# A change to a kernel

A Trainium2 kernel in raw Bass. Each change is traced through the code before it is run; then its result is given, and at the end why.

## The inputs

From the reference program:

~~~python
kernel_name = 'mk_gnn_resnorm_d2_gnn_r32_dc1c50'
~~~

The reference program's inputs, by name, type and shape:

~~~text
x: float32 [3125, 64]
src: int32 [103125]
dst: int32 [103125]
edge_type_32: int32 [103125]
L0_gnn_W: float32 [64, 64]
L0_gnn_b: float32 [64]
L1_gnn_basis: float32 [30, 64, 64]
L1_gnn_coeff: float32 [32, 30]
L1_gnn_self_weight: float32 [64, 64]
L1_gnn_bias: float32 [64]
~~~

## The kernel

This version passes the check below. Parts that the changes do not touch are left out, as marked.

~~~python
from contextlib import ExitStack
import concourse.bass as bass
from concourse import mybir
N, D, E, R, B = 3125, 64, 103125, 32, 30
LO, HI = 125, 25
P = 128
J = 4
GE = J * P
NG = -(-E // GE)
C = -(-NG // P)
GP = C * P
NPAIR = NG // 2
NQUAD = NG // 4
ONE = LO
W = 18
KW = W * HI
ND = N + 19
Q2 = 2
KW2 = Q2 * LO
ROUND = 12582912.0
FAR = -1048576.0
EPS = 1e-5
TOPVAL = 1024.0
TINY = 1e-30
HALVES = ((0, HI // 2 + 1), (HI // 2 + 1, HI))
RW = (R + 1) * D
KEYS, LOS, KEY2, ROWS = range(4)
def build(nc, x, src, dst, typ, w, b, basis, coeff, selfw, bias, out):
    fp32, i32 = mybir.dt.float32, mybir.dt.int32
    fp16 = mybir.dt.float16
    ALU, ACT, AX = mybir.AluOpType, mybir.ActivationFunctionType, mybir.AxisListType
    ctx = ExitStack()
    with ctx:
        def sb(name, shape, dt):
            return ctx.enter_context(nc.sbuf_tensor(name, shape, dt))
        def sem(name):
            return ctx.enter_context(nc.semaphore(name))
        rel_dram = nc.dram_tensor("rel_dram", (R, D, D), fp32, kind="Internal").ap()
        count_dram = nc.dram_tensor("count_dram", (HI, N), fp16, kind="Internal").ap()
        deg_dram = nc.dram_tensor("deg_dram", (N,), fp32, kind="Internal").ap()
        table = nc.dram_tensor("table", (N * R, D), fp32, kind="Internal").ap()
        adj = sb("adj", [P, HI, ND], fp16)
        adj_flat = adj[:, :, :].rearrange("p h n -> p (h n)")
        def inside(first_hi, words, dt=fp32):
            start = first_hi * ND
            return adj_flat[:, start:start + 2 * words].bitcast(dt)
        TM = C * GE
        TAIL = 12
        def tm(n, dt=fp32):
            start = 18 * ND + n * 2 * TM
            return adj_flat[:, start:start + 2 * TM].bitcast(dt)
# ... lines 52 to 54 left out
        LISTS = 18 * ND + 3 * 2 * TM
# ... lines 56 to 62 left out
        oh2 = inside(0, 2 * J * KW2).rearrange("p (s j k) -> p s j k", s=2, j=J)
        got = inside(13, 4 * J * D).rearrange("p (s j d) -> p s j d", s=4, j=J)
        acc = inside(4, (HI + Q2) * D)
        y = inside(7, HI * D).rearrange("p (h d) -> p h d", h=HI)
        iota_2 = inside(9, KW2)
        y2 = inside(10, HI * D).rearrange("p (h d) -> p h d", h=HI)
        u0 = sb("u0", [P, 2 * RW], fp16)
        split1 = u0[:, 0:HI * 2 * D].rearrange("p (h d) -> p h d", h=HI)
        xT = u0[0:D, 0:2 * J * P * 2].bitcast(fp32).rearrange("p (s n) -> p s n", s=2)
        rel16 = u0[:, :].rearrange("p (k n) -> p k n", k=2)
# ... lines 73 to 80 left out
        key2 = sb("key2", [P, J, GP], fp32)
        rows = sb("rows", [P, J, GP], fp32)
        prop = sb("prop", [P, HI, D], fp32)
        xs = sb("xs", [P, HI, D], fp32)
# ... lines 85 to 90 left out
        ident = sb("ident", [P, P], fp32)
        sm = sb("sm", [P, 6], fp32)
        sm2 = sb("sm2", [P, 6], fp32)
        tabl = sb("tabl", [D, GP], i32)
        bases, columns = tabl[0:1, :], tabl[32:33, :]
        cnts = sb("cnts", [1, 2], fp32)
        passes = sb("passes", [1, 2], i32)
        dinv = sb("dinv", [P, HI], fp32)
        dinv2 = sb("dinv2", [P, HI], fp32)
        rind = sb("rind", [P, HI], fp32)
        divisor = sb("divisor", [P, HI], fp32)
        deg = sb("deg", [P, HI], fp32)
# ... lines 103 to 110 left out
        top = sb("top", [P, 2], fp32)
# ... lines 112 to 117 left out
        idx = sb("idx", [P, 4, J], i32)
        count_part = split1[:, :, 0:HI]
# ... lines 120 to 124 left out
        ps = ctx.enter_context(nc.psum_tensor("ps", [P, 8, 512], fp32))
# ... lines 126 to 129 left out
        s_c0, s_ident, s_const, s_eid = (sem(n) for n in ("s_c0", "s_ident", "s_const", "s_eid"))
        s_head, s_wt, s_relps, s_relsb, s_xT, s_xTs, s_xw, s_xws = (sem(n) for n in ("s_head", "s_wt", "s_relps", "s_relsb", "s_xT", "s_xTs", "s_xw", "s_xws"))
        d_step = sem("d_step")
        s_keysF, s_keyT, s_keysb, s_rowT, s_rows, s_zero = (sem(n) for n in ("s_keysF", "s_keyT", "s_keysb", "s_rowT", "s_rows", "s_zero"))
        key_ready, win_done, win_free = (sem(n) for n in ("key_ready", "win_done", "win_free"))
        s_deg, s_prop, s_hop, s_hopfree, s_split2, s_var, s_std = (sem(n) for n in ("s_deg", "s_prop", "s_hop", "s_hopfree", "s_split2", "s_var", "s_std"))
        s_x1, s_x1ps, s_x1T, s_y, s_ysb, s_selfps, s_selfsb = (sem(n) for n in ("s_x1", "s_x1ps", "s_x1T", "s_y", "s_ysb", "s_selfps", "s_selfsb"))
        s_yout = [sem(f"s_yout{i}") for i in range(4)]
        s_adjfree, s_accz, slot_taken = sem("s_adjfree"), sem("s_accz"), sem("slot_taken")
        oh2_ready, msg_done, msg_free, idx_ready = (sem(n) for n in ("oh2_ready", "msg_done", "msg_free", "idx_ready"))
        s_got = [sem(f"s_got{i}") for i in range(4)]
        s_cnt, s_degp, lo_ready, s_away, s_lo1 = (sem(n) for n in ("s_cnt", "s_degp", "lo_ready", "s_away", "s_lo1"))
        s_id16, s_rel16, s_top, s_topT, s_onetop, s_scale = (sem(n) for n in ("s_id16", "s_rel16", "s_top", "s_topT", "s_onetop", "s_scale"))
        s_fd, s_fv, s_fs, s_fin, s_out = sem("s_fd"), sem("s_fv"), sem("s_fs"), sem("s_fin"), sem("s_out")
        block = ctx.enter_context(nc.Block())
        FULL = E // GE
        TOP = FULL - P
        LAST = E - FULL * GE
        @block.sync
        def _(sp):
            sp.wait_ge(s_pad, 3)
            for a, r, s in ((dst, raw[1], s_dst), (src, raw[0], s_src), (typ, raw[2], s_typ)):
                v = r.rearrange("p (c e) -> p c e", c=C)
                sp.dma_start(v[:, 0, :], a[0:P * GE].rearrange("(p e) -> p e", p=P)).then_inc(s, 16)
                sp.dma_start(v[0:TOP, 1, :], a[P * GE:FULL * GE].rearrange("(p e) -> p e", e=GE)).then_inc(s, 16)
                sp.dma_start(v[TOP:TOP + 1, 1, 0:LAST], a[FULL * GE:E].rearrange("(p e) -> p e", p=1)).then_inc(s, 16)
            sp.wait_ge(s_relsb, 8)
            sp.dma_start(rel_dram.rearrange("r i o -> r (i o)"), rel_sb[0:R, :]).then_inc(s_relw, 16)
            sp.wait_ge(s_relw, 16)
            sp.wait_ge(s_xw, 7)
            sp.dma_start(bvec, b[None, :].to_broadcast([P, D])).then_inc(s_bias, 16)
            sp.dma_start(biasvec, bias[None, :].to_broadcast([P, D])).then_inc(s_bias, 16)
            sp.wait_ge(s_prop, 1)
            sp.dma_start(count_dram[None, :, :], adj[ONE:ONE + 1, :, 0:N]).then_inc(s_cnt, 16)
            sp.wait_ge(s_cnt, 16)
            sp.dma_start(count_part[0:LO], count_dram.rearrange("h (p m) -> p h m", p=LO)).then_inc(s_cnt, 16)
            sp.wait_ge(s_degp, 1)
            sp.dma_start(deg_dram.rearrange("(p m) -> p m", p=LO), degp[0:LO, :]).then_inc(s_cnt, 16)
            sp.wait_ge(s_cnt, 48)
            sp.dma_start(degh, deg_dram.rearrange("(h l) -> h l", l=LO)).then_inc(s_cnt, 16)
            sp.wait_ge(s_deg, 1)
            for half in (relF[0:D], relF[D:2 * D]):
                sp.dma_start(half[:, 0:R * D].rearrange("i (r o) -> i r o", r=R), rel_dram.rearrange("r i o -> i r o")).then_inc(s_rel, 16)
                sp.dma_start(half[:, R * D:(R + 1) * D], selfw).then_inc(s_rel, 16)
            tv = table.rearrange("(n r) d -> n (r d)", r=R)
            for q in range(HI):
                for c in range(4):
                    sp.wait_ge(s_ysb, 4 * q + c + 1)
                    sp.dma_start(tv[q * LO:(q + 1) * LO, c * 512:(c + 1) * 512], stage[0:LO, c, :]).then_inc(s_yout[c], 16)
            for k, h in enumerate(HALVES):
                sp.wait_ge(s_fin, k + 1)
                sp.dma_start(out.rearrange("(h l) d -> l h d", l=LO)[:, h[0]:h[1], :], y[0:LO, h[0]:h[1], :]).then_inc(s_out, 16)
            sp.wait_ge(s_out, 32)
        @block.gpsimd
        def _(pool):
            pool.memset(raw[0], 0).then_inc(s_pad, 1)
            pool.memset(raw[1], N - 1).then_inc(s_pad, 1)
            pool.memset(raw[2], 0).then_inc(s_pad, 1)
            pool.memset(ident[:], 0.0).then_inc(s_c0, 1)
            pool.wait_ge(s_c0, 1)
            pool.affine_select(out=ident[:], in_=ident[:], compare_op=ALU.not_equal, fill=1.0, base=0,
                               pattern=[[-1, P]], channel_multiplier=1).then_inc(s_ident, 1)
            pool.iota(eid, [[1, GE]], base=P * GE - E, channel_multiplier=GE,
                      allow_small_or_imprecise_dtypes=True).then_inc(s_eid, 1)
            pool.iota(iota_k[:], [[1, KW]], base=0, channel_multiplier=0, allow_small_or_imprecise_dtypes=True).then_inc(s_const, 1)
            pool.memset(onesrow, 1.0).then_inc(s_c0, 1)
            pool.memset(ohl, 0.0).then_inc(s_c0, 1)
            pool.wait_ge(s_c0, 3)
            pool.memset(ohl[:, :, :, ONE:ONE + 1], 1.0).then_inc(s_lo1, 1)
            pool.nop().then_inc(s_const, 1)
            pool.memset(epsv[:], EPS).then_inc(s_const, 1)
            pool.memset(zero_first, 0.0).then_inc(s_zero, 1)
            pool.wait_ge(s_relw, 16)
            pool.memset(zero_weights, 0.0).then_inc(s_zero, 1)
            pool.wait_ge(s_keysF, 3)
            pool.memset(zero_raw, 0.0).then_inc(s_zero, 1)
            pool.memset(zero_rest, 0.0).then_inc(s_zero, 1)
            pool.wait_ge(s_keyT, 4)
            pool.memset(zero_lists[0], 0.0).then_inc(s_zero, 1)
            pool.wait_ge(s_rows, 1)
            m2 = pool.value_load(passes[0:1, 1:2], min_val=1, max_val=N)
            for c in range(4):
                pool.wait_ge(s_yout[c], 16 * HI)
            pool.iota(iota_2, [[1, KW2]], base=0, channel_multiplier=0, allow_small_or_imprecise_dtypes=True).then_inc(s_const, 1)
            with pool.Fori(0, m2) as v:
                def gather(g, s):
                    pool.wait_ge(idx_ready, v * NG + g + 1)
                    pool.sem_inc(slot_taken, 1)
                    for j in range(J):
                        pool.indirect_dma_start(got[:, s, j, :], None, table,
                                                bass.IndirectOffsetOnAxis(ap=idx[:, s, j:j + 1], axis=0)).then_inc(s_got[s], 16)
                with pool.Fori(0, NQUAD) as i:
                    for s in range(4):
                        gather(i * 4 + s, s)
                for s in range(2):
                    gather(NQUAD * 4 + s, s)
        @block.scalar
        def _(act):
            act.dma_start(wsb, w).then_inc(s_small, 16)
            act.dma_start(cfsb, coeff).then_inc(s_small, 16)
            act.dma_start(xs[0:LO, :, :], x.rearrange("(h l) d -> l h d", l=LO)).then_inc(s_x, 16)
            act.dma_start(basis_sb[0:B, :], basis.rearrange("b i o -> b (i o)")).then_inc(s_basis, 16)
            act.wait_ge(s_head, 2)
            act.copy(wt, ps[0:D, 0, 0:D]).then_inc(s_wt, 1)
            act.copy(cft, ps[0:B, 1, 0:R]).then_inc(s_wt, 1)
            for k in range(8):
                act.wait_ge(s_relps, k + 1)
                act.copy(rel_sb[0:R, k * 512:(k + 1) * 512], ps[0:R, 2 + k % 2, :]).then_inc(s_relsb, 1)
            def x_copy(k):
                n = min(4, HI - 4 * k)
                act.wait_ge(s_xT, k + 1)
                if k >= 2:
                    act.wait_ge(s_xw, k - 1)
                act.copy(xT[:, k % 2, 0:n * LO], ps[0:D, k % 2, 0:n * LO]).then_inc(s_xTs, 1)
            for k in range(7):
# ... lines 245 to 249 left out
                act.wait_ge(s_xw, k + 1)
                act.copy(prop[0:LO, 4 * k:4 * k + n, :], ps[0:LO, 6 + k % 2, 0:n * D].rearrange("p (n d) -> p n d", n=n)).then_inc(s_xws, 1)
            act.wait_ge(s_rows, 1)
            m1 = act.value_load(passes[0:1, 0:1], min_val=1, max_val=N)
            act.wait_ge(s_keysb, 4)
            act.wait_ge(s_const, 3)
            act.wait_ge(s_lo1, 1)
            act.sem_inc(lo_ready, 4)
            with act.Fori(0, m1) as v:
                def distance(g, s):
                    act.wait_ge(lo_ready, v * NG + g + 1)
                    for j in range(J):
                        last = act.activation(away4[:, s, j, :], iota_k[:, 0:LO], ACT.Abs, bias=los[:, j, bass.ds(g, 1)])
                    last.then_inc(s_away, 1)
                def one_hot(g, s):
                    act.wait_ge(s_away, v * NG + g + 1)
                    act.wait_ge(win_done, v * NG + g + 1)
                    act.activation(ohl[:, s, :, 0:LO], away4[:, s, :, :], ACT.Relu, scale=-1.0, bias=1.0).then_inc(lo_ready, 1)
# ... lines 268 to 272 left out
                distance(NG - 1, 1)
                one_hot(NG - 2, 0)
                one_hot(NG - 1, 1)
            act.wait_ge(s_var, 1)
            act.wait_ge(s_const, 3)
            act.activation(dinv[:], deg[:], ACT.Sqrt).then_inc(s_std, 1)
            def deviation(q):
                act.wait_ge(s_var, q + 2)
                act.activation(rstd[0:LO, q % 2:q % 2 + 1], mv[0:LO, 2 * (q % 2) + 1:2 * (q % 2) + 2], ACT.Sqrt, bias=epsv[0:LO, :]).then_inc(s_std, 1)
            deviation(0)
            for q in range(HI):
                act.wait_ge(s_x1ps, q + 1)
                act.copy(x1T[:, q % 2, 0:LO], ps16[:, 0:LO]).then_inc(s_x1T, 1)
                if q < HI - 1:
                    deviation(q + 1)
                for c in range(4):
                    act.wait_ge(s_y, 4 * q + c + 1)
                    if q >= 1:
                        act.wait_ge(s_yout[c], 16 * q)
                    act.activation(stage[0:LO, c, :], ps[0:LO, 3 + c, :], ACT.Copy, scale=scales[0:LO, 3:4]).then_inc(s_ysb, 1)
            act.wait_ge(s_rows, 1)
            m2 = act.value_load(passes[0:1, 1:2], min_val=1, max_val=N)
            with act.Fori(0, m2) as v:
                def number(g, s):
                    act.wait_ge(msg_done, v * NG + g + 1)
                    act.copy(idx[:, s, :], rows[:, :, bass.ds(g, 1)].rearrange("p j o -> p (j o)")).then_inc(idx_ready, 1)
                with act.Fori(0, NQUAD) as i:
                    for s in range(4):
                        number(i * 4 + s, s)
                for s in range(2):
                    number(NQUAD * 4 + s, s)
            def squares(k):
                h = HALVES[k]
                act.wait_ge(s_fv, k + 1)
                act.activation(y2[0:LO, h[0]:h[1], :], y[0:LO, h[0]:h[1], :], ACT.Square).then_inc(s_fs, 1)
            def deviations(k):
                g = var[0:LO, HALVES[k][0]:HALVES[k][1]]
                act.wait_ge(s_fv, 3 + k)
                act.activation(g, g, ACT.Sqrt, bias=epsv[0:LO, :], scale=1.0 / D).then_inc(s_fd, 1)
# ... lines 312 to 316 left out
        def _(pe):
# ... lines 318 to 328 left out
            def greatest(k):
                pe.wait_ge(s_top, k + 1)
                pe.transpose(ps[0:1, 2, 0:P], top[:, k:k + 1], ident[:]).then_inc(s_topT, 1)
                pe.wait_ge(s_onetop, k + 1)
                pe.matmul(ps[:, 2, 0:2], onesrow, one_top[0:1, 2 * k:2 * k + 2], start=True, stop=True).then_inc(s_topT, 1)
# ... lines 334 to 348 left out
            def x_transpose(k):
                n = min(4, HI - 4 * k)
                if k >= 2:
                    pe.wait_ge(s_xTs, k - 1)
                for m in range(n):
                    last = pe.transpose(ps[0:D, k % 2, m * LO:(m + 1) * LO], xs[0:LO, 4 * k + m, :], ident[0:LO, 0:LO])
                last.then_inc(s_xT, 1)
# ... lines 356 to 371 left out
            with pe.Fori(0, m1) as v:
                def window(g, s):
                    o = s % 2
                    pe.wait_ge(lo_ready, v * NG + g + 5)
                    pe.wait_ge(key_ready, v * NG + g + 1)
                    pe.wait_ge(win_free, v * NG + g + 1)
                    for j in range(J):
                        last = pe.matmul(ps[:, o, 0:KW], ohl[:, s, j, :], ohk[:, o, j, :], start=(j == 0), stop=(j == J - 1))
                    last.then_inc(win_done, 1)
                with pe.Fori(0, NQUAD) as i:
                    for s in range(4):
                        window(i * 4 + s, s)
                for s in range(2):
                    window(NQUAD * 4 + s, s)
            greatest(0)
            pe.wait_ge(s_scale, 1)
            pe.wait_ge(s_cnt, 64)
            pe.transpose(ps[0:LO, 2, 0:HI], degh, ident[0:HI, 0:HI]).then_inc(s_deg, 1)
            def hop(q, parts, n):
                if n >= 2:
                    pe.wait_ge(s_hopfree, n - 1)
                for h in range(HI):
                    last = pe.matmul(ps[0:LO, n % 2, 0:2 * D], adj[:, h, q * LO:(q + 1) * LO], parts[:, h, :], start=(h == 0), stop=(h == HI - 1))
                last.then_inc(s_hop, 1)
            pe.wait_ge(s_prop, 2)
            for q in range(HI):
                hop(q, split1, q)
                if q == 4:
                    greatest(1)
            pe.wait_ge(s_split2, HI)
            hop(0, split2, HI)
            hop(1, split2, HI + 1)
            for q in range(HI):
                if q == 0:
# ... lines 406 to 413 left out
                for c in range(4):
                    if q >= 1:
                        pe.wait_ge(s_ysb, 4 * (q - 1) + c + 1)
                    for k in range(2):
                        last = pe.matmul(ps[0:LO, 3 + c, :], x1T[:, q % 2, 0:LO], rel16[:, k, c * 512:(c + 1) * 512], start=(k == 0), stop=(k == 1))
                    last.then_inc(s_y, 1)
                if q >= 1:
                    pe.wait_ge(s_selfsb, q)
                for k in range(2):
                    last = pe.matmul(ps[0:LO, 7, 0:D], x1T[:, q % 2, 0:LO], rel16[:, k, R * D:RW], start=(k == 0), stop=(k == 1))
                last.then_inc(s_selfps, 1)
            m2 = pe.value_load(passes[0:1, 1:2], min_val=1, max_val=N)
            pe.wait_ge(s_selfsb, HI)
            pe.wait_ge(s_ysb, 4 * HI)
            pe.sem_inc(msg_done, 4)
            with pe.Fori(0, m2) as v:
                def add_up(g, s, nth):
                    o = s % 2
                    pe.wait_ge(oh2_ready, v * NG + g + 1)
                    pe.wait_ge(msg_free, v * NG + g + 1)
                    pe.wait_ge(s_got[s], nth * (16 * J))
                    for j in range(J):
                        for h in range(Q2):
                            last = pe.matmul(ps[0:LO, 2 * o + h, 0:D], oh2[:, o, j, h * LO:(h + 1) * LO], got[:, s, j, :],
                                             start=(j == 0), stop=(j == J - 1))
                    last.then_inc(msg_done, 1)
                with pe.Fori(0, NQUAD) as i:
                    for s in range(4):
                        add_up(i * 4 + s, s, v * (NQUAD + (s < 2)) + i + 1)
                for s in range(2):
                    add_up(NQUAD * 4 + s, s, v * (NQUAD + 1) + NQUAD + 1)
        @block.vector
        def _(dve):
            steps = [0]
            def step(ins):
                steps[0] += 1
                ins.then_inc(d_step, 1)
                dve.wait_ge(d_step, steps[0])
            def chunked(a, c):
                return a.rearrange("p (c e) -> p c e", c=C)[:, c, :]
# ... lines 454 to 488 left out
            dve.tensor_scalar(cnts[0:1, 0:1], cnts[0:1, 0:1], 1.0 / W, 0.5 / W - 0.5, ALU.mult, ALU.add)
            step(dve.tensor_scalar(cnts[0:1, 1:2], cnts[0:1, 1:2], 1.0 / KW2, 0.5 / KW2 - 0.5, ALU.mult, ALU.add))
            step(dve.tensor_scalar(cnts[:], cnts[:], ROUND, -ROUND, ALU.add, ALU.add))
            step(dve.tensor_scalar(passes[:], cnts[:], 1.0, None, ALU.add))
            dve.nop().then_inc(s_rows, 1)
            for k, to in enumerate((los, rows, keys, key2)):
                for c in range(C):
# ... lines 496 to 498 left out
                step(last)
                dve.nop().then_inc(s_keysb, 1)
            dve.memset(zero_lists[1], 0.0).then_inc(s_zero, 1)
            m1 = dve.value_load(passes[0:1, 0:1], min_val=1, max_val=N)
            dve.wait_ge(s_const, 3)
            dve.wait_ge(s_zero, 6)
            dve.sem_inc(win_free, 2)
            with dve.Fori(0, m1) as v:
                def one_hots(g, s):
                    for j in range(J):
                        last = dve.tensor_scalar(ohk[:, s, j, :], iota_k[:], keys[:, j, bass.ds(g, 1)], None, ALU.is_equal)
                    last.then_inc(key_ready, 1)
                def add_window(g, s, done):
                    base = dve.value_load(bases[0:1, bass.ds(g, 1)], min_val=0, max_val=N)
                    dve.wait_ge(win_done, done + 4)
                    dve.wait_ge(win_free, done + 1)
                    a = adj[:, :, bass.ds(base, W)]
                    dve.tensor_tensor(a, a, ps[:, s, 0:KW].rearrange("p (n h) -> p h n", h=HI), ALU.add).then_inc(win_free, 1)
# ... lines 517 to 531 left out
            def magnitude(k, of, want):
                step(dve.tensor_reduce(top[:, k:k + 1] if want == P else top[0:want, k:k + 1], of, axis=AX.XY if len(of.shape) == 3 else AX.X, op=ALU.max, apply_absolute_value=True))
                dve.nop().then_inc(s_top, 1)
            def scale(k):
                dve.wait_ge(s_topT, 2 * k + 1)
                a, c = one_top[0:1, 2 * k:2 * k + 1], one_top[0:1, 2 * k + 1:2 * k + 2]
                step(dve.tensor_reduce(a, ps[0:1, 2, 0:P], axis=AX.X, op=ALU.max))
                step(dve.tensor_scalar(c, a, TINY, 1.0 / TOPVAL, ALU.max, ALU.mult))
                step(dve.reciprocal(a, c))
                dve.nop().then_inc(s_onetop, 1)
                dve.wait_ge(s_topT, 2 * k + 2)
                step(dve.tensor_copy(scales[:, 2 * k:2 * k + 2], ps[:, 2, 0:2]))
                dve.nop().then_inc(s_scale, 1)
            dve.wait_ge(s_xws, 7)
            step(dve.memset(top[:], 0.0))
            magnitude(0, prop[0:LO].rearrange("p h d -> p (h d)"), LO)
            scale(0)
            step(dve.tensor_scalar(prop[0:LO], prop[0:LO], scales[0:LO, 0:1], None, ALU.mult))
            dve.wait_ge(s_cnt, 32)
            step(dve.tensor_reduce(degp[0:LO, :], count_part[0:LO].rearrange("p h m -> p m h"), axis=AX.X, op=ALU.add))
            dve.nop().then_inc(s_degp, 1)
            dve.memset(split1, 0.0)
            step(dve.memset(split2, 0.0))
            dve.wait_ge(s_deg, 1)
            step(dve.tensor_scalar(divisor[0:LO, :], ps[0:LO, 2, 0:HI], 1.0, None, ALU.max))
            step(dve.tensor_scalar(deg[0:LO, :], ps[0:LO, 2, 0:HI], 1.0, None, ALU.add))
            dve.nop().then_inc(s_var, 1)
            step(dve.reciprocal(rind[0:LO, :], divisor[0:LO, :]))
            dve.wait_ge(s_std, 1)
            step(dve.reciprocal(dinv[:], dinv[:]))
            dve.tensor_tensor(dinv2[:], dinv[:], dinv[:], ALU.mult)
            dve.tensor_scalar(dinv_s[:], dinv[:], scales[:, 1:2], None, ALU.mult)
            def over_blocks(a):
                return a[0:LO, :, None].to_broadcast([LO, HI, D])
            def two_parts(to, of):
                step(dve.tensor_copy(to(0), of))
                step(dve.tensor_tensor(to(1), of, to(0), ALU.subtract))
            step(dve.tensor_tensor(prop[0:LO], prop[0:LO], over_blocks(dinv), ALU.mult))
            two_parts(lambda k: split1[0:LO, :, k * D:(k + 1) * D], prop[0:LO, :, :])
            dve.nop().then_inc(s_prop, 1)
            step(dve.tensor_tensor(prop[0:LO], prop[0:LO], over_blocks(dinv2), ALU.mult))
            def hop_sum(n):
                dve.wait_ge(s_hop, n + 1)
                step(dve.tensor_reduce(tmp[0:LO, 0, :], ps[0:LO, n % 2, 0:2 * D].rearrange("p (k d) -> p d k", k=2), axis=AX.X, op=ALU.add))
                dve.nop().then_inc(s_hopfree, 1)
            for q in range(HI):
                hop_sum(q)
                step(dve.scalar_tensor_tensor(prop[0:LO, q, :], tmp[0:LO, 0, :], dinv2[0:LO, q:q + 1], prop[0:LO, q, :], ALU.mult, ALU.add))
                two_parts(lambda k: split2[0:LO, q, k * D:(k + 1) * D], prop[0:LO, q, :])
                dve.nop().then_inc(s_split2, 1)
                if q == 3:
                    dve.wait_ge(s_rel, 64)
                    magnitude(1, relF, P)
                if q == 4:
                    scale(1)
            dve.wait_ge(s_bias, 32)
            step(dve.tensor_tensor(prop[0:LO], prop[0:LO], over_blocks(dinv_s), ALU.mult))
            step(dve.tensor_tensor(prop[0:LO], prop[0:LO], bvec[0:LO, None, :].to_broadcast([LO, HI, D]), ALU.add))
            step(dve.tensor_scalar(rel16[:, 0, :], relF, scales[:, 2:3], None, ALU.mult))
            step(dve.scalar_tensor_tensor(rel16[:, 1, :], relF, scales[:, 2:3], rel16[:, 0, :], ALU.mult, ALU.subtract))
            dve.nop().then_inc(s_rel16, 1)
            def self_part(q):
                step(dve.tensor_tensor(xs[0:LO, q, :], x1[0:LO, q % 2, :], biasvec[0:LO, :], ALU.add))
                dve.wait_ge(s_selfps, q + 1)
                dve.scalar_tensor_tensor(xs[0:LO, q, :], ps[0:LO, 7, 0:D], scales[0:LO, 3:4], xs[0:LO, q, :], ALU.mult, ALU.add).then_inc(s_selfsb, 1)
            for q in range(HI):
# ... lines 598 to 607 left out
                two_parts(lambda k: x16[0:LO, q % 2, k, :], x1[0:LO, q % 2, :])
                dve.nop().then_inc(s_x1, 1)
                if q >= 1:
                    self_part(q - 1)
            self_part(HI - 1)
            dve.wait_ge(s_selfsb, HI)
            m2 = dve.value_load(passes[0:1, 1:2], min_val=1, max_val=N)
            a3 = acc[0:LO, 0:HI * D].rearrange("p (h d) -> p h d", h=HI)
            dve.memset(acc[:, HI * D:], 0.0).then_inc(s_accz, 1)
            dve.tensor_tensor(a3, xs[0:LO], over_blocks(divisor), ALU.mult).then_inc(s_accz, 1)
            dve.wait_ge(s_accz, 2)
            dve.wait_ge(s_const, 4)
            dve.sem_inc(msg_free, 2)
            with dve.Fori(0, m2) as v:
                def one_hots2(g, s, n):
                    dve.wait_ge(msg_done, n + 2)
                    dve.tensor_tensor(oh2[:, s, :, :], iota_2[:, None, :].to_broadcast([P, J, KW2]),
                                      key2[:, :, bass.ds(g, 1)].to_broadcast([P, J, KW2]), ALU.is_equal).then_inc(oh2_ready, 1)
                def add_message(g, s, done):
                    col = dve.value_load(columns[0:1, bass.ds(g, 1)], min_val=0, max_val=HI * D)
                    dve.wait_ge(msg_done, done + 4)
                    dve.wait_ge(msg_free, done + 1)
                    a = acc[0:LO, bass.ds(col, Q2 * D)].rearrange("p (q d) -> p q d", q=Q2)
                    dve.tensor_tensor(a, a, ps[0:LO, 2 * s:2 * s + 2, 0:D], ALU.add).then_inc(msg_free, 1)
                one_hots2(0, 0, v * NG + 1)
                with dve.Fori(0, NPAIR - 1) as i:
                    g = i * 2
                    one_hots2(g + 1, 1, v * NG + g + 2)
                    add_message(g, 0, v * NG + g + 1)
                    one_hots2(g + 2, 0, v * NG + g + 3)
                    add_message(g + 1, 1, v * NG + g + 2)
                one_hots2(NG - 1, 1, v * NG + NG)
                add_message(NG - 2, 0, v * NG + NG - 1)
                add_message(NG - 1, 1, v * NG + NG)
                dve.tensor_scalar(key2[:], key2[:], -float(KW2), None, ALU.add).then_inc(s_accz, 1)
                dve.tensor_scalar(columns, columns, float(Q2 * D), float(HI * D), ALU.add, ALU.min).then_inc(s_accz, 1)
                dve.wait_ge(s_accz, v * 2 + 4)
            def over(a, h):
                return a[0:LO, h[0]:h[1], None].to_broadcast([LO, h[1] - h[0], D])
            for h in HALVES:
# ... lines 648 to 665 left out
_INS = ['x', 'src', 'dst', 'edge_type_32', 'L0_gnn_W', 'L0_gnn_b', 'L1_gnn_basis', 'L1_gnn_coeff', 'L1_gnn_self_weight', 'L1_gnn_bias']
def kernel(**inputs):
# ... lines 668 to 673 left out
    for name in _INS:
        a = _np.ascontiguousarray(inputs[name])
        arrays[f"in_{name}"] = a
        args.append(nc.dram_tensor(f"in_{name}", a.shape, _mybir.dt.from_np(a.dtype), kind="ExternalInput").ap())
    out = nc.dram_tensor("out", (N, D), _mybir.dt.float32, kind="ExternalOutput").ap()
# ... lines 679 to 682 left out
~~~

## The check

Each version is built for the chip and then run in the instruction-level simulator with its race detector on. The run must end, and the outputs must be finite and agree with the reference within bounds. A version can fail by a data race, a semaphore race, a deadlock, NaN or inf, wrong values, a read of memory that it has not written, or a refusal by the build. The simulator fills memory that was never written with NaN and refuses most reads of bytes that still belong to an earlier tile.

## Change 1, to the kernel above

~~~diff
--- before.py
+++ after.py
@@ -1,4 +1,5 @@
 from contextlib import ExitStack
+from types import SimpleNamespace
 import concourse.bass as bass
 from concourse import mybir
 N, D, E, R, B = 3125, 64, 103125, 32, 30
@@ -22,6 +23,8 @@
 EPS = 1e-5
 TOPVAL = 1024.0
 TINY = 1e-30
+EXACT = 1.0
+DEG, HOP1, HOP2 = range(3)
 HALVES = ((0, HI // 2 + 1), (HI // 2 + 1, HI))
 RW = (R + 1) * D
 KEYS, LOS, KEY2, ROWS = range(4)
@@ -38,6 +41,7 @@
         rel_dram = nc.dram_tensor("rel_dram", (R, D, D), fp32, kind="Internal").ap()
         count_dram = nc.dram_tensor("count_dram", (HI, N), fp16, kind="Internal").ap()
         deg_dram = nc.dram_tensor("deg_dram", (N,), fp32, kind="Internal").ap()
+        feature_dram = nc.dram_tensor("feature_dram", (N, D), fp32, kind="Internal").ap()
         table = nc.dram_tensor("table", (N * R, D), fp32, kind="Internal").ap()
         adj = sb("adj", [P, HI, ND], fp16)
         adj_flat = adj[:, :, :].rearrange("p h n -> p (h n)")
@@ -66,6 +70,10 @@
         y = inside(7, HI * D).rearrange("p (h d) -> p h d", h=HI)
         iota_2 = inside(9, KW2)
         y2 = inside(10, HI * D).rearrange("p (h d) -> p h d", h=HI)
+        sources = inside(12, J * GP).rearrange("p (j g) -> p j g", j=J)
+        key2_kept = inside(15, J * GP).rearrange("p (j g) -> p j g", j=J)
+        columns_kept = inside(17, GP, i32)[32:33, :]
+        ones = inside(18, HI * D).rearrange("p (h d) -> p h d", h=HI)
         u0 = sb("u0", [P, 2 * RW], fp16)
         split1 = u0[:, 0:HI * 2 * D].rearrange("p (h d) -> p h d", h=HI)
         xT = u0[0:D, 0:2 * J * P * 2].bitcast(fp32).rearrange("p (s n) -> p s n", s=2)
@@ -94,7 +102,7 @@
         tabl = sb("tabl", [D, GP], i32)
         bases, columns = tabl[0:1, :], tabl[32:33, :]
         cnts = sb("cnts", [1, 2], fp32)
-        passes = sb("passes", [1, 2], i32)
+        passes = sb("passes", [1, 3], i32)
         dinv = sb("dinv", [P, HI], fp32)
         dinv2 = sb("dinv2", [P, HI], fp32)
         rind = sb("rind", [P, HI], fp32)
@@ -135,9 +143,16 @@
         s_deg, s_prop, s_hop, s_hopfree, s_split2, s_var, s_std = (sem(n) for n in ("s_deg", "s_prop", "s_hop", "s_hopfree", "s_split2", "s_var", "s_std"))
         s_x1, s_x1ps, s_x1T, s_y, s_ysb, s_selfps, s_selfsb = (sem(n) for n in ("s_x1", "s_x1ps", "s_x1T", "s_y", "s_ysb", "s_selfps", "s_selfsb"))
         s_yout = [sem(f"s_yout{i}") for i in range(4)]
-        s_adjfree, s_accz, slot_taken = sem("s_adjfree"), sem("s_accz"), sem("slot_taken")
-        oh2_ready, msg_done, msg_free, idx_ready = (sem(n) for n in ("oh2_ready", "msg_done", "msg_free", "idx_ready"))
-        s_got = [sem(f"s_got{i}") for i in range(4)]
+        s_adjfree, s_many, s_manyT, s_flag = (sem(n) for n in ("s_adjfree", "s_many", "s_manyT", "s_flag"))
+        def sum_signals(name):
+            one = SimpleNamespace()
+            one.made, one.stored, one.iota, one.acc, one.step = (sem(f"{name}_{n}") for n in ("made", "stored", "iota", "acc", "step"))
+            one.idx_ready, one.taken, one.oh_ready = (sem(f"{name}_{n}") for n in ("idx_ready", "taken", "oh_ready"))
+            one.done, one.free, one.cleared = (sem(f"{name}_{n}") for n in ("done", "free", "cleared"))
+            one.got = [sem(f"{name}_got{i}") for i in range(4)]
+            return one
+        MSG = sum_signals("msg")
+        EDGE = [sum_signals(n) for n in ("deg", "hop1", "hop2")]
         s_cnt, s_degp, lo_ready, s_away, s_lo1 = (sem(n) for n in ("s_cnt", "s_degp", "lo_ready", "s_away", "s_lo1"))
         s_id16, s_rel16, s_top, s_topT, s_onetop, s_scale = (sem(n) for n in ("s_id16", "s_rel16", "s_top", "s_topT", "s_onetop", "s_scale"))
         s_fd, s_fv, s_fs, s_fin, s_out = sem("s_fd"), sem("s_fv"), sem("s_fs"), sem("s_fin"), sem("s_out")
@@ -171,6 +186,13 @@
             for half in (relF[0:D], relF[D:2 * D]):
                 sp.dma_start(half[:, 0:R * D].rearrange("i (r o) -> i r o", r=R), rel_dram.rearrange("r i o -> i r o")).then_inc(s_rel, 16)
                 sp.dma_start(half[:, R * D:(R + 1) * D], selfw).then_inc(s_rel, 16)
+            sp.wait_ge(s_flag, 1)
+            many = sp.value_load(passes[0:1, 2:3], min_val=0, max_val=1)
+            for k, features in ((DEG, ones), (HOP1, prop), (HOP2, prop)):
+                with sp.If(many != 0):
+                    sp.wait_ge(EDGE[k].made, 1)
+                    sp.dma_start(feature_dram.rearrange("(h l) d -> l h d", l=LO), features[0:LO, :, :]).then_inc(EDGE[k].stored, 16)
+                    sp.wait_ge(EDGE[k].stored, 16)
             tv = table.rearrange("(n r) d -> n (r d)", r=R)
             for q in range(HI):
                 for c in range(4):
@@ -196,7 +218,6 @@
             pool.memset(ohl, 0.0).then_inc(s_c0, 1)
             pool.wait_ge(s_c0, 3)
             pool.memset(ohl[:, :, :, ONE:ONE + 1], 1.0).then_inc(s_lo1, 1)
-            pool.nop().then_inc(s_const, 1)
             pool.memset(epsv[:], EPS).then_inc(s_const, 1)
             pool.memset(zero_first, 0.0).then_inc(s_zero, 1)
             pool.wait_ge(s_relw, 16)
@@ -206,23 +227,32 @@
             pool.memset(zero_rest, 0.0).then_inc(s_zero, 1)
             pool.wait_ge(s_keyT, 4)
             pool.memset(zero_lists[0], 0.0).then_inc(s_zero, 1)
-            pool.wait_ge(s_rows, 1)
-            m2 = pool.value_load(passes[0:1, 1:2], min_val=1, max_val=N)
+            def gather_all(S, rows_of):
+                m2 = pool.value_load(passes[0:1, 1:2], min_val=1, max_val=N)
+                with pool.Fori(0, m2) as v:
+                    def gather(g, s):
+                        pool.wait_ge(S.idx_ready, v * NG + g + 1)
+                        pool.sem_inc(S.taken, 1)
+                        for j in range(J):
+                            pool.indirect_dma_start(got[:, s, j, :], None, rows_of,
+                                                    bass.IndirectOffsetOnAxis(ap=idx[:, s, j:j + 1], axis=0)).then_inc(S.got[s], 16)
+                    with pool.Fori(0, NQUAD) as i:
+                        for s in range(4):
+                            gather(i * 4 + s, s)
+                    for s in range(2):
+                        gather(NQUAD * 4 + s, s)
+            pool.wait_ge(s_flag, 1)
+            many = pool.value_load(passes[0:1, 2:3], min_val=0, max_val=1)
+            for S in EDGE:
+                with pool.If(many != 0):
+                    pool.wait_ge(S.made, 1)
+                    pool.iota(iota_2, [[1, KW2]], base=0, channel_multiplier=0, allow_small_or_imprecise_dtypes=True).then_inc(S.iota, 1)
+                    pool.wait_ge(S.stored, 16)
+                    gather_all(S, feature_dram)
             for c in range(4):
                 pool.wait_ge(s_yout[c], 16 * HI)
-            pool.iota(iota_2, [[1, KW2]], base=0, channel_multiplier=0, allow_small_or_imprecise_dtypes=True).then_inc(s_const, 1)
-            with pool.Fori(0, m2) as v:
-                def gather(g, s):
-                    pool.wait_ge(idx_ready, v * NG + g + 1)
-                    pool.sem_inc(slot_taken, 1)
-                    for j in range(J):
-                        pool.indirect_dma_start(got[:, s, j, :], None, table,
-                                                bass.IndirectOffsetOnAxis(ap=idx[:, s, j:j + 1], axis=0)).then_inc(s_got[s], 16)
-                with pool.Fori(0, NQUAD) as i:
-                    for s in range(4):
-                        gather(i * 4 + s, s)
-                for s in range(2):
-                    gather(NQUAD * 4 + s, s)
+            pool.iota(iota_2, [[1, KW2]], base=0, channel_multiplier=0, allow_small_or_imprecise_dtypes=True).then_inc(MSG.iota, 1)
+            gather_all(MSG, table)
         @block.scalar
         def _(act):
             act.dma_start(wsb, w).then_inc(s_small, 16)
@@ -252,7 +282,7 @@
             act.wait_ge(s_rows, 1)
             m1 = act.value_load(passes[0:1, 0:1], min_val=1, max_val=N)
             act.wait_ge(s_keysb, 4)
-            act.wait_ge(s_const, 3)
+            act.wait_ge(s_const, 2)
             act.wait_ge(s_lo1, 1)
             act.sem_inc(lo_ready, 4)
             with act.Fori(0, m1) as v:
@@ -273,9 +303,26 @@
                 distance(NG - 1, 1)
                 one_hot(NG - 2, 0)
                 one_hot(NG - 1, 1)
-            act.wait_ge(s_var, 1)
-            act.wait_ge(s_const, 3)
-            act.activation(dinv[:], deg[:], ACT.Sqrt).then_inc(s_std, 1)
+            def number_all(S, of):
+                m2 = act.value_load(passes[0:1, 1:2], min_val=1, max_val=N)
+                with act.Fori(0, m2) as v:
+                    def number(g, s):
+                        act.wait_ge(S.done, v * NG + g + 1)
+                        act.copy(idx[:, s, :], of[:, :, bass.ds(g, 1)].rearrange("p j o -> p (j o)")).then_inc(S.idx_ready, 1)
+                    with act.Fori(0, NQUAD) as i:
+                        for s in range(4):
+                            number(i * 4 + s, s)
+                    for s in range(2):
+                        number(NQUAD * 4 + s, s)
+            act.wait_ge(s_flag, 1)
+            many = act.value_load(passes[0:1, 2:3], min_val=0, max_val=1)
+            for k in (DEG, HOP1, HOP2):
+                with act.If(many != 0):
+                    act.wait_ge(EDGE[k].made, 1)
+                    number_all(EDGE[k], sources)
+                if k == DEG:
+                    act.wait_ge(s_var, 1)
+                    act.activation(dinv[:], deg[:], ACT.Sqrt).then_inc(s_std, 1)
             def deviation(q):
                 act.wait_ge(s_var, q + 2)
                 act.activation(rstd[0:LO, q % 2:q % 2 + 1], mv[0:LO, 2 * (q % 2) + 1:2 * (q % 2) + 2], ACT.Sqrt, bias=epsv[0:LO, :]).then_inc(s_std, 1)
@@ -290,17 +337,7 @@
                     if q >= 1:
                         act.wait_ge(s_yout[c], 16 * q)
                     act.activation(stage[0:LO, c, :], ps[0:LO, 3 + c, :], ACT.Copy, scale=scales[0:LO, 3:4]).then_inc(s_ysb, 1)
-            act.wait_ge(s_rows, 1)
-            m2 = act.value_load(passes[0:1, 1:2], min_val=1, max_val=N)
-            with act.Fori(0, m2) as v:
-                def number(g, s):
-                    act.wait_ge(msg_done, v * NG + g + 1)
-                    act.copy(idx[:, s, :], rows[:, :, bass.ds(g, 1)].rearrange("p j o -> p (j o)")).then_inc(idx_ready, 1)
-                with act.Fori(0, NQUAD) as i:
-                    for s in range(4):
-                        number(i * 4 + s, s)
-                for s in range(2):
-                    number(NQUAD * 4 + s, s)
+            number_all(MSG, rows)
             def squares(k):
                 h = HALVES[k]
                 act.wait_ge(s_fv, k + 1)
@@ -383,10 +420,39 @@
                         window(i * 4 + s, s)
                 for s in range(2):
                     window(NQUAD * 4 + s, s)
+            def add_up_all(S):
+                m2 = pe.value_load(passes[0:1, 1:2], min_val=1, max_val=N)
+                pe.sem_inc(S.done, 4)
+                with pe.Fori(0, m2) as v:
+                    def add_up(g, s, nth):
+                        o = s % 2
+                        pe.wait_ge(S.oh_ready, v * NG + g + 1)
+                        pe.wait_ge(S.free, v * NG + g + 1)
+                        pe.wait_ge(S.got[s], nth * (16 * J))
+                        for j in range(J):
+                            for h in range(Q2):
+                                last = pe.matmul(ps[0:LO, 2 * o + h, 0:D], oh2[:, o, j, h * LO:(h + 1) * LO], got[:, s, j, :],
+                                                 start=(j == 0), stop=(j == J - 1))
+                        last.then_inc(S.done, 1)
+                    with pe.Fori(0, NQUAD) as i:
+                        for s in range(4):
+                            add_up(i * 4 + s, s, v * (NQUAD + (s < 2)) + i + 1)
+                    for s in range(2):
+                        add_up(NQUAD * 4 + s, s, v * (NQUAD + 1) + NQUAD + 1)
             greatest(0)
+            pe.wait_ge(s_many, 1)
+            pe.transpose(ps[0:1, 3, 0:P], top[:, 1:2], ident[:]).then_inc(s_manyT, 1)
             pe.wait_ge(s_scale, 1)
             pe.wait_ge(s_cnt, 64)
             pe.transpose(ps[0:LO, 2, 0:HI], degh, ident[0:HI, 0:HI]).then_inc(s_deg, 1)
+            pe.wait_ge(s_flag, 1)
+            many = pe.value_load(passes[0:1, 2:3], min_val=0, max_val=1)
+            def edge_by_edge(k):
+                with pe.If(many != 0):
+                    pe.wait_ge(EDGE[k].made, 1)
+                    add_up_all(EDGE[k])
+                    pe.wait_ge(EDGE[k].cleared, 1)
+            edge_by_edge(DEG)
             def hop(q, parts, n):
                 if n >= 2:
                     pe.wait_ge(s_hopfree, n - 1)
@@ -394,11 +460,13 @@
                     last = pe.matmul(ps[0:LO, n % 2, 0:2 * D], adj[:, h, q * LO:(q + 1) * LO], parts[:, h, :], start=(h == 0), stop=(h == HI - 1))
                 last.then_inc(s_hop, 1)
             pe.wait_ge(s_prop, 2)
+            edge_by_edge(HOP1)
             for q in range(HI):
                 hop(q, split1, q)
                 if q == 4:
                     greatest(1)
             pe.wait_ge(s_split2, HI)
+            edge_by_edge(HOP2)
             hop(0, split2, HI)
             hop(1, split2, HI + 1)
             for q in range(HI):
@@ -422,26 +490,9 @@
                 for k in range(2):
                     last = pe.matmul(ps[0:LO, 7, 0:D], x1T[:, q % 2, 0:LO], rel16[:, k, R * D:RW], start=(k == 0), stop=(k == 1))
                 last.then_inc(s_selfps, 1)
-            m2 = pe.value_load(passes[0:1, 1:2], min_val=1, max_val=N)
             pe.wait_ge(s_selfsb, HI)
             pe.wait_ge(s_ysb, 4 * HI)
-            pe.sem_inc(msg_done, 4)
-            with pe.Fori(0, m2) as v:
-                def add_up(g, s, nth):
-                    o = s % 2
-                    pe.wait_ge(oh2_ready, v * NG + g + 1)
-                    pe.wait_ge(msg_free, v * NG + g + 1)
-                    pe.wait_ge(s_got[s], nth * (16 * J))
-                    for j in range(J):
-                        for h in range(Q2):
-                            last = pe.matmul(ps[0:LO, 2 * o + h, 0:D], oh2[:, o, j, h * LO:(h + 1) * LO], got[:, s, j, :],
-                                             start=(j == 0), stop=(j == J - 1))
-                    last.then_inc(msg_done, 1)
-                with pe.Fori(0, NQUAD) as i:
-                    for s in range(4):
-                        add_up(i * 4 + s, s, v * (NQUAD + (s < 2)) + i + 1)
-                for s in range(2):
-                    add_up(NQUAD * 4 + s, s, v * (NQUAD + 1) + NQUAD + 1)
+            add_up_all(MSG)
         @block.vector
         def _(dve):
             steps = [0]
@@ -489,7 +540,7 @@
             dve.tensor_scalar(cnts[0:1, 0:1], cnts[0:1, 0:1], 1.0 / W, 0.5 / W - 0.5, ALU.mult, ALU.add)
             step(dve.tensor_scalar(cnts[0:1, 1:2], cnts[0:1, 1:2], 1.0 / KW2, 0.5 / KW2 - 0.5, ALU.mult, ALU.add))
             step(dve.tensor_scalar(cnts[:], cnts[:], ROUND, -ROUND, ALU.add, ALU.add))
-            step(dve.tensor_scalar(passes[:], cnts[:], 1.0, None, ALU.add))
+            step(dve.tensor_scalar(passes[0:1, 0:2], cnts[:], 1.0, None, ALU.add))
             dve.nop().then_inc(s_rows, 1)
             for k, to in enumerate((los, rows, keys, key2)):
                 for c in range(C):
@@ -500,7 +551,7 @@
                 dve.nop().then_inc(s_keysb, 1)
             dve.memset(zero_lists[1], 0.0).then_inc(s_zero, 1)
             m1 = dve.value_load(passes[0:1, 0:1], min_val=1, max_val=N)
-            dve.wait_ge(s_const, 3)
+            dve.wait_ge(s_const, 2)
             dve.wait_ge(s_zero, 6)
             dve.sem_inc(win_free, 2)
             with dve.Fori(0, m1) as v:
@@ -547,14 +598,80 @@
             magnitude(0, prop[0:LO].rearrange("p h d -> p (h d)"), LO)
             scale(0)
             step(dve.tensor_scalar(prop[0:LO], prop[0:LO], scales[0:LO, 0:1], None, ALU.mult))
+            a3 = acc[0:LO, 0:HI * D].rearrange("p (h d) -> p h d", h=HI)
+            def sum_all(S):
+                m2 = dve.value_load(passes[0:1, 1:2], min_val=1, max_val=N)
+                dve.wait_ge(S.iota, 1)
+                dve.sem_inc(S.free, 2)
+                with dve.Fori(0, m2) as v:
+                    def one_hots2(g, s, n):
+                        dve.wait_ge(S.done, n + 2)
+                        dve.tensor_tensor(oh2[:, s, :, :], iota_2[:, None, :].to_broadcast([P, J, KW2]),
+                                          key2[:, :, bass.ds(g, 1)].to_broadcast([P, J, KW2]), ALU.is_equal).then_inc(S.oh_ready, 1)
+                    def add_message(g, s, done):
+                        col = dve.value_load(columns[0:1, bass.ds(g, 1)], min_val=0, max_val=HI * D)
+                        dve.wait_ge(S.done, done + 4)
+                        dve.wait_ge(S.free, done + 1)
+                        a = acc[0:LO, bass.ds(col, Q2 * D)].rearrange("p (q d) -> p q d", q=Q2)
+                        dve.tensor_tensor(a, a, ps[0:LO, 2 * s:2 * s + 2, 0:D], ALU.add).then_inc(S.free, 1)
+                    one_hots2(0, 0, v * NG + 1)
+                    with dve.Fori(0, NPAIR - 1) as i:
+                        g = i * 2
+                        one_hots2(g + 1, 1, v * NG + g + 2)
+                        add_message(g, 0, v * NG + g + 1)
+                        one_hots2(g + 2, 0, v * NG + g + 3)
+                        add_message(g + 1, 1, v * NG + g + 2)
+                    one_hots2(NG - 1, 1, v * NG + NG)
+                    add_message(NG - 2, 0, v * NG + NG - 1)
+                    add_message(NG - 1, 1, v * NG + NG)
+                    dve.tensor_scalar(key2[:], key2[:], -float(KW2), None, ALU.add).then_inc(S.acc, 1)
+                    dve.tensor_scalar(columns, columns, float(Q2 * D), float(HI * D), ALU.add, ALU.min).then_inc(S.acc, 1)
+                    dve.wait_ge(S.acc, v * 2 + 2)
             dve.wait_ge(s_cnt, 32)
             step(dve.tensor_reduce(degp[0:LO, :], count_part[0:LO].rearrange("p h m -> p m h"), axis=AX.X, op=ALU.add))
             dve.nop().then_inc(s_degp, 1)
+            step(dve.tensor_reduce(top[0:LO, 1:2], count_part[0:LO], axis=AX.XY, op=ALU.max))
+            step(dve.tensor_scalar(top[0:LO, 1:2], top[0:LO, 1:2], EXACT, None, ALU.is_ge))
+            dve.nop().then_inc(s_many, 1)
+            dve.wait_ge(s_manyT, 1)
+            step(dve.tensor_reduce(cnts[0:1, 0:1], ps[0:1, 3, 0:P], axis=AX.X, op=ALU.max))
+            step(dve.tensor_copy(passes[0:1, 2:3], cnts[0:1, 0:1]))
+            dve.nop().then_inc(s_flag, 1)
+            many = dve.value_load(passes[0:1, 2:3], min_val=0, max_val=1)
             dve.memset(split1, 0.0)
             step(dve.memset(split2, 0.0))
             dve.wait_ge(s_deg, 1)
             step(dve.tensor_scalar(divisor[0:LO, :], ps[0:LO, 2, 0:HI], 1.0, None, ALU.max))
             step(dve.tensor_scalar(deg[0:LO, :], ps[0:LO, 2, 0:HI], 1.0, None, ALU.add))
+            def edge_by_edge(k, use):
+                with dve.If(many != 0):
+                    S = EDGE[k]
+                    count = [0]
+                    def then(ins):
+                        count[0] += 1
+                        ins.then_inc(S.step, 1)
+                        dve.wait_ge(S.step, count[0])
+                    then(dve.tensor_scalar(sources, rows[:], 1.0 / R, 0.5 / R - 0.5, ALU.mult, ALU.add))
+                    then(dve.tensor_scalar(sources, sources, ROUND, -ROUND, ALU.add, ALU.add))
+                    then(dve.tensor_copy(key2_kept, key2[:]))
+                    then(dve.tensor_copy(columns_kept, columns))
+                    then(dve.memset(acc, 0.0))
+                    if k == DEG:
+                        then(dve.memset(ones, 1.0))
+                    dve.nop().then_inc(S.made, 1)
+                    sum_all(S)
+                    then(dve.tensor_copy(key2[:], key2_kept))
+                    then(dve.tensor_copy(columns, columns_kept))
+                    use(then)
+                    then(dve.memset(adj_flat[:, :], 0.0))
+                    dve.nop().then_inc(S.cleared, 1)
+            def use_degrees(then):
+                degrees = a3[:, :, 0]
+                then(dve.tensor_scalar(divisor[0:LO, :], degrees, 1.0, None, ALU.max))
+                then(dve.tensor_scalar(deg[0:LO, :], degrees, 1.0, None, ALU.add))
+            def use_sums(then):
+                then(dve.tensor_tensor(prop[0:LO], prop[0:LO], a3, ALU.add))
+            edge_by_edge(DEG, use_degrees)
             dve.nop().then_inc(s_var, 1)
             step(dve.reciprocal(rind[0:LO, :], divisor[0:LO, :]))
             dve.wait_ge(s_std, 1)
@@ -569,6 +686,7 @@
             step(dve.tensor_tensor(prop[0:LO], prop[0:LO], over_blocks(dinv), ALU.mult))
             two_parts(lambda k: split1[0:LO, :, k * D:(k + 1) * D], prop[0:LO, :, :])
             dve.nop().then_inc(s_prop, 1)
+            edge_by_edge(HOP1, use_sums)
             step(dve.tensor_tensor(prop[0:LO], prop[0:LO], over_blocks(dinv2), ALU.mult))
             def hop_sum(n):
                 dve.wait_ge(s_hop, n + 1)
@@ -584,6 +702,7 @@
                     magnitude(1, relF, P)
                 if q == 4:
                     scale(1)
+            edge_by_edge(HOP2, use_sums)
             dve.wait_ge(s_bias, 32)
             step(dve.tensor_tensor(prop[0:LO], prop[0:LO], over_blocks(dinv_s), ALU.mult))
             step(dve.tensor_tensor(prop[0:LO], prop[0:LO], bvec[0:LO, None, :].to_broadcast([LO, HI, D]), ALU.add))
@@ -611,37 +730,9 @@
                     self_part(q - 1)
             self_part(HI - 1)
             dve.wait_ge(s_selfsb, HI)
-            m2 = dve.value_load(passes[0:1, 1:2], min_val=1, max_val=N)
-            a3 = acc[0:LO, 0:HI * D].rearrange("p (h d) -> p h d", h=HI)
-            dve.memset(acc[:, HI * D:], 0.0).then_inc(s_accz, 1)
-            dve.tensor_tensor(a3, xs[0:LO], over_blocks(divisor), ALU.mult).then_inc(s_accz, 1)
-            dve.wait_ge(s_accz, 2)
-            dve.wait_ge(s_const, 4)
-            dve.sem_inc(msg_free, 2)
-            with dve.Fori(0, m2) as v:
-                def one_hots2(g, s, n):
-                    dve.wait_ge(msg_done, n + 2)
-                    dve.tensor_tensor(oh2[:, s, :, :], iota_2[:, None, :].to_broadcast([P, J, KW2]),
-                                      key2[:, :, bass.ds(g, 1)].to_broadcast([P, J, KW2]), ALU.is_equal).then_inc(oh2_ready, 1)
-                def add_message(g, s, done):
-                    col = dve.value_load(columns[0:1, bass.ds(g, 1)], min_val=0, max_val=HI * D)
-                    dve.wait_ge(msg_done, done + 4)
-                    dve.wait_ge(msg_free, done + 1)
-                    a = acc[0:LO, bass.ds(col, Q2 * D)].rearrange("p (q d) -> p q d", q=Q2)
-                    dve.tensor_tensor(a, a, ps[0:LO, 2 * s:2 * s + 2, 0:D], ALU.add).then_inc(msg_free, 1)
-                one_hots2(0, 0, v * NG + 1)
-                with dve.Fori(0, NPAIR - 1) as i:
-                    g = i * 2
-                    one_hots2(g + 1, 1, v * NG + g + 2)
-                    add_message(g, 0, v * NG + g + 1)
-                    one_hots2(g + 2, 0, v * NG + g + 3)
-                    add_message(g + 1, 1, v * NG + g + 2)
-                one_hots2(NG - 1, 1, v * NG + NG)
-                add_message(NG - 2, 0, v * NG + NG - 1)
-                add_message(NG - 1, 1, v * NG + NG)
-                dve.tensor_scalar(key2[:], key2[:], -float(KW2), None, ALU.add).then_inc(s_accz, 1)
-                dve.tensor_scalar(columns, columns, float(Q2 * D), float(HI * D), ALU.add, ALU.min).then_inc(s_accz, 1)
-                dve.wait_ge(s_accz, v * 2 + 4)
+            dve.memset(acc[:, HI * D:], 0.0)
+            step(dve.tensor_tensor(a3, xs[0:LO], over_blocks(divisor), ALU.mult))
+            sum_all(MSG)
             def over(a, h):
                 return a[0:LO, h[0]:h[1], None].to_broadcast([LO, h[1] - h[0], D])
             for h in HALVES:
~~~

### Trace

1. Hunks in order.
 - Constants `EXACT = 1.0` and `DEG, HOP1, HOP2`.
 - New DRAM `feature_dram`.
 - New views in `adj`: `sources`, `key2_kept`, `columns_kept`, `ones`.
 - `passes` becomes [1, 3].
 - Semaphore set `MSG` plus three `EDGE` sets, and `s_many`, `s_manyT`, `s_flag`.
 - SP: three conditional stores to `feature_dram`.
 - Pool: one `s_const` nop removed, `gather_all`, three conditional gathers, `MSG.iota`.
 - ACT: `s_const` 3 becomes 2, `number_all`, three conditional calls.
 - PE: `add_up_all`, a flag transpose into bank 3, three conditional sums over banks 0 to 3.
 - DVE: the flag, `sum_all`, `edge_by_edge`, and `s_accz` replaced by `S.acc` and `step`.

2. Is the new path taken? `top[0:LO, 1:2]` becomes the maximum count compared `is_ge` with 1.0. With 103125 edges some count is at least 1, so `many` is 1. The edge path runs three times, and every hop by matrix then reads an `adj` cleared by `dve.memset(adj_flat[:, :], 0.0)`.

3. Overlaps in `adj`, with ND = 3144, in fp16 elements:
 - `oh2` 0–4000 (2·4·250 words)
 - `acc` 12576–16032 (27·64 words)
 - `iota_2` 28296–28796
 - `sources` 37728–39776 (1024 words)
 - `got` 40872–42920
 - `key2_kept` 47160–49208
 - `columns_kept` 53448–53960
 - `ones` 56592–59792

 All are disjoint and below 78600.

4. Does anything still read `adj` when DEG begins? The store to `count_dram` is the earlier reader. DVE has passed `dve.wait_ge(s_cnt, 32)`, which follows it. For HOP1, `adj` was cleared, and PE waits `EDGE[k].cleared` before its hops. For HOP2, `hop_sum(24)` waited `s_hop` 25, so every reader of `split1` hops has finished. The two `split2` hops stand after `edge_by_edge(HOP2)` on PE.

5. Flag chain. `top` is memset over all partitions, then column 1 is written on 125 rows. PE transposes it into bank 3 after `s_many`; DVE reads bank 3 after `s_manyT`. PE may meanwhile transpose the degrees into bank 2, another bank. The Trainium skill's PSUM page makes bank and quadrant the unit of collision, so these do not meet. `magnitude(1, ...)` overwrites column 1 only after `s_manyT` was waited for. `passes[0:1, 2:3]` is copied under `step` before `s_flag`, and all five engines wait `s_flag` before loading it.

6. Could the start deadlock? PE passes `greatest(0)`, then `s_many`, then `s_cnt` 64. SP supplies 48 and 64 after `s_degp`, before SP's own `s_flag` wait. DVE posts `s_degp` before `s_many`, and waits `s_deg` only after `s_flag`. PE posts `s_deg` before waiting `s_flag`. No cycle. SP also issues the `relF` loads before the conditional stores, so `s_rel` 64 arrives for q = 3.

7. DEG loop by hand: NG = 202, NQUAD = 50, NPAIR = 101. PE adds 4 to `S.done`, DVE adds 2 to `S.free`. ACT g = 0 to 3 need `S.done` 1 to 4 and pass at once; g = 4 needs 5, the completion of matmul 0, so slot 0 of `idx` and `got` is free. `one_hots2(0, 0, 1)` needs 3, `one_hots2(1, 1, 2)` needs 4, `one_hots2(2, 0, 3)` needs 5. `add_message(0)` needs done 5 and free 2; g = 1 needs done 6 and free 3, so the read-modify-write of `acc` is ordered.
 Middle: g = 100 on PE needs `oh_ready` 101, `free` 101, hence add 98 done, the same bank pair; `got[0]` needs 26·64 for i = 25. Last: g = 201, slot 1, nth = 51, after 50 trips plus one, matching Pool's 51 gathers. A second pass starts at v·202 and v·51, consistent.

8. The removed `s_accz` block had base 2 from the two initial writes and waited `v * 2 + 4`. `S.acc` begins at 0 and waits `v * 2 + 2`, matching two increments per pass. For MSG the memset of the tail has no own wait, but `step` waits on the later DVE instruction; the PSUM page states that VectorE's queue is strict FIFO, and `acc` is not touched by another engine here.

9. `s_const`: before, iota, nop, epsv, iota_2 gave 4. Now iota and epsv give 2, and both printed early waits say 2. The final iota posts `MSG.iota`, which `sum_all` waits for. A wait in an omitted line cannot be checked.

10. Are all sources of new reads written? `rows[:]` spans all 256 groups; its writes are in partly omitted lines, but the loop over C treats it as it treats `key2`, which was read whole already. `sources`: row 32n + t gives n + t/32 + 1/64 − 0.5, within 0.485 of n, so rounding yields n. `columns_kept` is written and read on partition 32 as int32.

11. Stale lists? Each pass alters `key2` and `columns`. Both are restored under `then` before the memset that clears the copies. The next phase and MSG thus begin from the original values.

12. `feature_dram` order across phases: the HOP1 store waits `EDGE[HOP1].made`. DVE posts this after `add_message(201)` of DEG, hence after PE's matmuls, which waited for all gathers. The gathers wait `S.stored` 16, the full DMA count, as the DMA page requires. DVE's write to `prop` in `use_sums` follows the same chain, so SP's read of `prop` is finished.

13. Could the ACT reads of `sources` race with the clearing memset? ACT posts `idx_ready` on the copy; Pool, `got`, PE and `S.done` follow, and DVE has waited for the last. The chain closes it.

14. Values. DEG sums ones into `divisor` and `deg`, replacing counts. HOP1 adds the sum to `prop` before `dinv2`; the matrix hop adds 0·`split1` = 0, finite since `split1` was memset on all partitions. HOP2 adds sums before `dinv_s`; the later hop sums are zero. The use of those sums is in an omitted part, but zero contributes nothing additive. The 25 KiB matrix form and the edge form agree in direction, both keyed by the destination as the shared degrees show.

15. PSUM across phases: bank 2 holds the degrees, read under `step` before `made`. Hop banks 0 and 1 are released by `hop_sum(24)` before HOP2. After HOP2, `cleared` orders DVE's last reads before `hop(0, split2, HI)`.

16. Build limits: the sets hold 15 semaphores each, 60 in all, against ten removed; the printed total stays below the 256 on the core, of which some are reserved. `If` on an engine and the register use of the copied loops rest on the builder, about which the Trainium skill does not say.

17. Weighing: no fault was followed to a failure. The riskiest new access is the clearing of `adj_flat` between phases while other engines use its views. It is closed by `dve.wait_ge(S.done, done + 4)` before it and `pe.wait_ge(EDGE[k].cleared, 1)` after it. A pass is expected, with some residue for registers, conditionals and omitted lines.

Verdict before the run: it passes the check (chance of passing: 77 in 100).

### Result

The version passed the check.

## Why change 1 passed

A near version deadlocked:

~~~text
DeadlockException: Deadlock detected!
simulate(): machine quiescent with 7 timeline(s) still parked — deadlock:
  Core 0: DVE waits for an instruction of its own.
  The program has branches, so an instruction said to be still to come may never run.
  Core 0: DVE is stuck at I-5157 (RegisterAlu, just before kernel.py:663): deg_acc (Sem173) is 2 and must be >= 4. DVE I-5150 (TensorScalarPtr, kernel.py:627) adds 1 on each pass of its loop, and DVE is stuck in that loop at I-5157; 1 more instruction would add to it.
[cut]
~~~

From that version to this one (the hunks that bear on the fault; 6 others are left out):

~~~diff
--- before.py
+++ after.py
@@ -627,5 +627,5 @@
                     dve.tensor_scalar(key2[:], key2[:], -float(KW2), None, ALU.add).then_inc(S.acc, 1)
                     dve.tensor_scalar(columns, columns, float(Q2 * D), float(HI * D), ALU.add, ALU.min).then_inc(S.acc, 1)
-                    dve.wait_ge(S.acc, v * 2 + 4)
+                    dve.wait_ge(S.acc, v * 2 + 2)
             dve.wait_ge(s_cnt, 32)
             step(dve.tensor_reduce(degp[0:LO, :], count_part[0:LO].rearrange("p h m -> p m h"), axis=AX.X, op=ALU.add))
@@ -731,7 +731,6 @@
             self_part(HI - 1)
             dve.wait_ge(s_selfsb, HI)
-            dve.memset(acc[:, HI * D:], 0.0).then_inc(MSG.acc, 1)
-            dve.tensor_tensor(a3, xs[0:LO], over_blocks(divisor), ALU.mult).then_inc(MSG.acc, 1)
-            dve.wait_ge(MSG.acc, 2)
+            dve.memset(acc[:, HI * D:], 0.0)
+            step(dve.tensor_tensor(a3, xs[0:LO], over_blocks(divisor), ALU.mult))
             sum_all(MSG)
             def over(a, h):
~~~

The likeliest break is moving a one-use loop into `sum_all`, which now runs for four semaphore sets. In the near version `sum_all` ended each pass with `dve.wait_ge(S.acc, v * 2 + 4)`. That base suits only `MSG`, where the acc `memset` and the `a3` product each added 1 to `MSG.acc` beforehand.

In the DEG call nothing printed adds to `S.acc` before the loop. The `key2` and `columns` updates bring it to 2 in pass v = 0, while the wait asks for 4. The message says so: "deg_acc (Sem173) is 2 and must be >= 4". The two increments of the next pass lie behind the wait that needs them.

In this version the wait is `v * 2 + 2`. The two preset increments are gone from `MSG.acc`, and `step(...)` waits for the initial product instead. So 2, 4, … is met in all four calls. The deciding rule comes from the code and the message: a wait on a semaphore that only its own engine raises may ask only for increments already issued.

The passing kernel was safe because its single loop always had two increments on `s_accz` first. The message shows that the DEG body was entered in the near version; the value of `many` there is not printed.

On a chip. No chip run of this version is shown, and a pass in the simulator leaves that open.

The trace in hindsight. Step 8 decided it: `S.acc` begins at 0, gains two per pass and is asked for `v * 2 + 2`.

Step 5, "all five engines wait `s_flag`", is false: SP, Pool, ACT and PE wait, four; DVE posts it and relies on `step`.

Step 14, "25 KiB matrix form", is false: 25·3144·2 is 157200 bytes per partition.

Step 7, "A second pass starts at v·202 and v·51", holds for slots 0 and 1; slots 2 and 3 start at v·50.

Steps 9, 10, 14 and 16 rested on left-out lines or a guess (`s_const`, the `rows` encoding, edge direction, `If` and registers). Except for the direction of the matrix form, whose `adj` was cleared, the pass settles these for the tested inputs in the simulator only.

To carry over. When a loop used once becomes a shared function with its own semaphore per call, recount each wait from the value that semaphore has at entry in every call; a constant that counted one caller's preset increments hangs the others.
